# A change to a kernel

A Trainium2 kernel in raw Bass. Each change is traced through the code before it is run; then its result is given, and at the end why.

## The reference

~~~python
import numpy as np
import jax
import jax.numpy as jnp
def _softmax(x, axis=-1):
    return jax.nn.softmax(x, axis=axis)
def _gelu(x):
    return jax.nn.gelu(x, approximate=True)
def _silu(x):
    return jax.nn.silu(x)
def _sigmoid(x):
    return jax.nn.sigmoid(x)
def _layernorm(x, axis=-1, eps=1e-05):
    m = jnp.mean(x, axis=axis, keepdims=True)
    v = jnp.var(x, axis=axis, keepdims=True)
    return (x - m) / jnp.sqrt(v + eps)
def _scatter_add(tgt, idx, src, axis=0):
    return tgt.at[idx].add(src)
def _segment_sum(src, seg, n):
    return jax.ops.segment_sum(src, seg, n)
kernel_name = 'mk_adj_resnorm_d2_adj_r2_c2de1d'
def setup_inputs(seed: int=0):
    np.random.seed(seed)
    _w = jnp.asarray
    def _rec_inputs():
        import jax
        import jax.numpy as jnp
        _gk = jax.random.key(seed)
        x = 7.22e-05 + 1 * jax.random.normal(jax.random.fold_in(_gk, 1), (128, 64, 512), jnp.float32)
        _a = jax.random.bernoulli(jax.random.fold_in(_gk, 2), 0.0625, (64, 64))
        _a = jnp.logical_or(_a, jnp.swapaxes(_a, -1, -2))
        _a = jnp.logical_or(_a, jnp.eye(64, dtype=bool))
        _af = _a.astype(jnp.float32)
        adj = _af
        return (x, adj)
    x, adj = _rec_inputs()
    def _L0_gnn_setup():
        import jax, jax.numpy as jnp
        import numpy as np
        EPS = 1e-08
        def _row_stochastic_causal(A, causal_mask):
            A = A * causal_mask
            deg = jnp.maximum(A.sum(axis=-1, keepdims=True), EPS)
            return A / deg
        key = jax.random.key(seed)
        k = jax.random.split(key, 5)
        B, N, D = (4, 1024, 512)
        s = 1.0 / np.sqrt(D)
        h = jax.random.normal(k[0], (B, N, D), dtype=jnp.float32)
        W_lang = jax.random.normal(k[1], (D, D), dtype=jnp.float32) * s
        W_grav = jax.random.normal(k[2], (D, D), dtype=jnp.float32) * s
        W_V = jax.random.normal(k[3], (D, D), dtype=jnp.float32) * s
        W_O = jax.random.normal(k[4], (D, D), dtype=jnp.float32) * s
        causal_mask = jnp.tril(jnp.ones((N, N), dtype=jnp.float32))
        gate_logit = jnp.zeros((), jnp.float32)
        log_sigma = jnp.zeros((), jnp.float32)
        return {'h': h, 'causal_mask': causal_mask, 'W_lang': W_lang, 'W_grav': W_grav, 'W_V': W_V, 'W_O': W_O, 'gate_logit': gate_logit, 'log_sigma': log_sigma}
    _L0_gnn_all = _L0_gnn_setup()
    _L0_gnn_in = {k: v for k, v in _L0_gnn_all.items() if k in ('W_lang', 'W_grav', 'W_V', 'W_O', 'gate_logit', 'log_sigma')}
    del _L0_gnn_all
    def _L1_gnn_setup():
        import jax, jax.numpy as jnp
        import numpy as np
        DIM = 199
        K_HOP = 3
        def _khop_support(n, k):
            A = np.eye(n, dtype=np.float64)
            idx = np.arange(n)
            A[idx, (idx + 1) % n] = 1.0
            A[(idx + 1) % n, idx] = 1.0
            S = np.linalg.matrix_power(A, k)
            return (S > 0).astype(np.float32)
        key = jax.random.key(seed)
        kx, kk = jax.random.split(key)
        batch, n, f = (128, DIM, 512)
        x = jax.random.normal(kx, (batch, n, f), dtype=jnp.float32)
        support = jnp.asarray(_khop_support(n, K_HOP))
        limit = float(np.sqrt(6.0 / (n + n)))
        kernel = jax.random.uniform(kk, (n, n), minval=-limit, maxval=limit, dtype=jnp.float32)
        bias = jnp.zeros((f,), dtype=jnp.float32)
        return {'x': x, 'support': support, 'kernel': kernel, 'bias': bias}
    _L1_gnn_all = _L1_gnn_setup()
    _L1_gnn_in = {k: v for k, v in _L1_gnn_all.items() if k in ('bias',)}
    del _L1_gnn_all
    return {'x': x, 'adj': adj, 'L0_gnn_W_lang': _L0_gnn_in['W_lang'], 'L0_gnn_W_grav': _L0_gnn_in['W_grav'], 'L0_gnn_W_V': _L0_gnn_in['W_V'], 'L0_gnn_W_O': _L0_gnn_in['W_O'], 'L0_gnn_gate_logit': _L0_gnn_in['gate_logit'], 'L0_gnn_log_sigma': _L0_gnn_in['log_sigma'], 'L1_gnn_bias': _L1_gnn_in['bias']}
def reference(x, adj, L0_gnn_W_lang, L0_gnn_W_grav, L0_gnn_W_V, L0_gnn_W_O, L0_gnn_gate_logit, L0_gnn_log_sigma, L1_gnn_bias):
    import jax
    import jax.numpy as jnp
    def _L0_gnn_ref(h, causal_mask, W_lang, W_grav, W_V, W_O, gate_logit, log_sigma):
        import jax, jax.numpy as jnp
        import numpy as np
        EPS = 1e-08
        def _row_stochastic_causal(A, causal_mask):
            A = A * causal_mask
            deg = jnp.maximum(A.sum(axis=-1, keepdims=True), EPS)
            return A / deg
        z_l = jnp.einsum('bnd,ed->bne', h, W_lang)
        z_g = jnp.einsum('bnd,ed->bne', h, W_grav)
        v = jnp.einsum('bnd,ed->bne', h, W_V)
        N = h.shape[-2]
        not_eye = 1.0 - jnp.eye(N, dtype=h.dtype)
        zn = z_l / jnp.maximum(jnp.linalg.norm(z_l, axis=-1, keepdims=True), EPS)
        A_l = jnp.maximum(jnp.einsum('bnd,bmd->bnm', zn, zn), 0.0) * not_eye
        sq = jnp.sum(z_g * z_g, axis=-1, keepdims=True)
        d2 = jnp.maximum(sq + jnp.swapaxes(sq, -1, -2) - 2.0 * jnp.einsum('bnd,bmd->bnm', z_g, z_g), 0.0)
        sigma = jnp.exp(log_sigma)
        A_g = jnp.exp(-d2 / (2.0 * sigma * sigma)) * not_eye
        K_l = _row_stochastic_causal(A_l, causal_mask)
        K_g = _row_stochastic_causal(A_g, causal_mask)
        w_l = jax.nn.sigmoid(gate_logit)
        K = w_l * K_l + (1.0 - w_l) * K_g
        out = jnp.einsum('bnm,bmd->bnd', K, v)
        return jnp.einsum('bnd,ed->bne', out, W_O)
    def _L1_gnn_ref(x, support, kernel, bias):
        import jax, jax.numpy as jnp
        import numpy as np
        DIM = 199
        K_HOP = 3
        def _khop_support(n, k):
            A = np.eye(n, dtype=np.float64)
            idx = np.arange(n)
            A[idx, (idx + 1) % n] = 1.0
            A[(idx + 1) % n, idx] = 1.0
            S = np.linalg.matrix_power(A, k)
            return (S > 0).astype(np.float32)
        W = support * kernel
        out = jnp.einsum('bnf,nm->bmf', x, W)
        out = out + bias
        return out
    x = _layernorm(x + _L0_gnn_ref(x, adj, L0_gnn_W_lang, L0_gnn_W_grav, L0_gnn_W_V, L0_gnn_W_O, L0_gnn_gate_logit, L0_gnn_log_sigma), axis=-1)
    x = _layernorm(x + _L1_gnn_ref(x, adj, adj, L1_gnn_bias), axis=-1)
    return x
_drawn_inputs = setup_inputs
def setup_inputs(seed=0):
    import zlib
    import numpy as np
    out = dict(_drawn_inputs(seed))
    spreads = {'L1_gnn_bias': (0.0, 0.1)}
    factors = {}
    for name, (base, spread) in spreads.items():
        noise = np.random.default_rng([zlib.crc32(name.encode()), seed]).standard_normal(out[name].shape)
        drawn = base * np.exp(spread * noise) if base else spread * noise
        out[name] = jnp.asarray(drawn.astype(out[name].dtype))
    for name, factor in factors.items():
        out[name] = (out[name] * factor).astype(out[name].dtype)
    return out
~~~

## The kernel

This version passes the check below. Parts that the changes do not touch are left out, as marked.

~~~python
from contextlib import ExitStack
import concourse.bass as bass
from concourse import mybir
GRAPHS, NODES, DIM = 128, 64, 512
PART = 128
TOKENS = GRAPHS * NODES
BLOCK = 512
NB = TOKENS // BLOCK
TPB = BLOCK // PART
DC = DIM // PART
TRI = DC * (DC + 1) // 2
FILLS = 2 * DC + TPB
RING = 4
SQUARE = 32
QUADRANTS = PART // SQUARE
WARM_UP = 8
EPS = 1e-8
LN_EPS = 1e-5
STEPS = ("TURN_A TURN_B SUM_1 SUM_2 SUM_3 SUM_4 SUM_5 SUM_6 SUM_7 SUM DIAG SQ SQ_MAX GRAV_ROWS DIAG_R COS_ROWS "
         "DIAG_LO DIST COS A_LANG A_GRAV DEG DEG_MAX DEG_INV FACTOR SCALED K_SUM K_TURNED").split()
ATTN_STEPS = len(STEPS)
(TURN_B, SUM, DIAG, SQ, SQ_MAX, GRAV_ROWS, DIAG_R, COS_ROWS, DIAG_LO, DIST, COS, A_GRAV, DEG, DEG_MAX,
 DEG_INV, FACTOR, SCALED, K_SUM, K_TURNED) = (STEPS.index(name) + 1 for name in (
     "TURN_B SUM DIAG SQ SQ_MAX GRAV_ROWS DIAG_R COS_ROWS DIAG_LO DIST COS A_GRAV DEG DEG_MAX DEG_INV "
     "FACTOR SCALED K_SUM K_TURNED").split())
def tri(i, j):
    return (i * DC - i * (i - 1) // 2 + (j - i)) * PART
def build(nc, x, xT, adj, w_lang, w_grav, w_v, w_oT, gate, log_sigma, bias, consts, out):
    fp32, fp32r = mybir.dt.float32, mybir.dt.float32r
    ALU, ACT, AX = mybir.AluOpType, mybir.ActivationFunctionType, mybir.AxisListType
    x_blk = x.rearrange("(s t p) d -> s p t d", t=TPB, p=PART)
    out_blk = out.rearrange("(s t p) d -> s p t d", t=TPB, p=PART)
    with ExitStack() as ctx:
        def sb(name, shape, dt=fp32):
            return ctx.enter_context(nc.sbuf_tensor(name, shape, dt))
        def sem(name):
            return ctx.enter_context(nc.semaphore(name))
# ... lines 38 to 49 left out
        turned = sb("turned", [PART, TPB, 2, NODES])
        S = sb("S", [PART, 2, TPB, NODES])
        D = sb("D", [PART, 2, TPB, NODES])
        D_hi = sb("D_hi", [PART, 2, TPB, NODES], fp32r)
        D_lo = sb("D_lo", [PART, 2, TPB, NODES], fp32r)
        same_r = sb("same_r", [PART, PART], fp32r)
        K = sb("K", [PART, TPB, NODES])
        K_turned = sb("K_turned", [PART, TPB, NODES])
        KT = sb("KT", [PART, TPB, PART])
# ... lines 59 to 64 left out
        w_stage = sb("w_stage", [PART, DC, DIM])
        h1_full = w_stage
        o_last = hT
        W1 = sb("W1", [PART, PART])
        W1_hi = sb("W1_hi", [PART, PART], fp32r)
        W1_lo = sb("W1_lo", [PART, PART], fp32r)
        cst = sb("cst", [PART, PART + NODES])
        same = cst[:, 0:PART]
        eye = cst[:, PART:PART + NODES]
        adj2 = sb("adj2", [PART, NODES])
        mask = sb("mask", [PART, NODES])
        bias_b = sb("bias_b", [PART, DIM])
        bias_hi = sb("bias_hi", [1, DIM], fp32r)
        bias_lo = sb("bias_lo", [1, DIM], fp32r)
        ones = sb("ones", [1, PART], fp32r)
        scal = sb("scal", [PART, 2])
        gain = sb("gain", [PART, 2, TPB])
        wtmp = sb("wtmp", [PART, 4])
        neg_c = sb("neg_c", [PART, 1])
        sq = sb("sq", [PART, 2, TPB])
        rq = sb("rq", [PART, TPB])
        rn = sb("rn", [PART, TPB])
        deg = sb("deg", [PART, 2, TPB])
        anchor = sb("anchor", [PART, 1])
        minus_half = sb("minus_half", [PART, TPB])
# ... lines 90 to 97 left out
        ring = [ctx.enter_context(nc.psum_tensor(f"ring{b}", [PART, BLOCK], fp32))
                for b in range(RING)]
        lowp = ctx.enter_context(nc.psum_tensor("lowp", [PART, TPB, 2, PART], fp32))
        highp = ctx.enter_context(nc.psum_tensor("highp", [PART, 2, BLOCK], fp32))
        low2 = lowp[:, :, :, :].rearrange("p (b t) w n -> p b (t w n)", b=2)
        high2 = highp[:, :, :]
        bcast = low2[:, 0, :].rearrange("p (w t n) -> p w t n", w=2, t=TPB)
        mix_bank = [low2[:, 0, :], low2[:, 1, :], high2[:, 0, :], high2[:, 1, :]]
        w_loaded = [sem(f"w_loaded{n}") for n in range(4 * DC)]
        small_loaded = sem("small_loaded")
# ... lines 108 to 114 left out
        dve_setup = sem("dve_setup")
# ... lines 116 to 120 left out
        proj_lo = sem("proj_lo")
        gram_filled = sem("gram_filled")
        attn_step = sem("attn_step")
        diag_hi_ready = sem("diag_hi_ready")
        rnorm_ready = sem("rnorm_ready")
        bcast_filled = sem("bcast_filled")
        exp_ready = sem("exp_ready")
        kt_diag = sem("kt_diag")
        kt_off = sem("kt_off")
# ... lines 130 to 138 left out
        mix_taken = sem("mix_taken")
# ... lines 140 to 143 left out
        SMALL_LOADS = 6
# ... lines 145 to 147 left out
        def ge(eng, semaphore, value):
            if not isinstance(value, int) or value > 0:
                eng.wait_ge(semaphore, value)
        def live(s, back):
            return not isinstance(s, int) or 0 <= s - back < NB
        def pipeline(eng, iteration):
            iteration(0, 0)
            iteration(1, 1)
            with eng.Fori(1, NB // 2 - 1) as i:
                iteration(2 * i, 0)
                iteration(2 * i + 1, 1)
            for s in range(NB - 2, NB + 2):
                iteration(s, s % 2)
# ... lines 161 to 164 left out
            dst = KT[q * SQUARE:(q + 1) * SQUARE, :, m * SQUARE:(m + 1) * SQUARE]
            src = K_turned[m * SQUARE:(m + 1) * SQUARE, :, q % 2 * SQUARE:(q % 2 + 1) * SQUARE]
            return dst, src
        def is_last(k):
            return isinstance(k, int) and k == NB - 1
        HALF = TPB // 2
        LAST_H1 = 2 * TPB * (NB - 1)
        block = ctx.enter_context(nc.Block())
        @block.sync
        def _(sp):
            def load_weight(n, w):
                for c in range(DC):
                    sp.dma_start(w_raw[n][:, c, :], w[c * PART:(c + 1) * PART, :])\
                        .then_inc(w_loaded[n * DC + c], 16)
            load_weight(0, w_lang)
            load_weight(1, w_grav)
            load_weight(2, w_v)
            sp.dma_start(hT[:, :, :], xT[0]).then_inc(hT_loaded, 16)
            load_weight(3, w_oT)
            sp.dma_start(cst[:, :], consts).then_inc(small_loaded, 16)
            for g in range(2):
                sp.dma_start(adj2[g * NODES:(g + 1) * NODES, :], adj).then_inc(small_loaded, 16)
            sp.dma_start(bias_b[:, :], bias.to_broadcast([PART, DIM])).then_inc(small_loaded, 16)
            sp.dma_start(scal[:, 0:1], gate.to_broadcast([PART, 1])).then_inc(small_loaded, 16)
            sp.dma_start(scal[:, 1:2], log_sigma.to_broadcast([PART, 1])).then_inc(small_loaded, 16)
            sp.wait_ge(hT_lo_ready, 1)
            sp.dma_start(hT[:, :, :], xT[1]).then_inc(hT_loaded, 16)
            def iteration(s, p):
                if live(s, 2) and is_last(s - 2):
                    for t in range(TPB):
                        if t < TPB - 1:
                            sp.wait_ge(out_ready, TPB * (s - 2) + t + 1)
                        else:
                            sp.wait_ge(out_ready_dve, 1)
                        sp.dma_start(out_blk[s - 2, :, t, :], o_last[:, t, :]).then_inc(out_stored, 16)
                elif live(s, 2):
                    sp.wait_ge(out_ready, TPB * (s - 1))
                    sp.dma_start(out_blk[s - 2], o[:, :, :]).then_inc(out_stored, 16)
                if live(s, -2):
                    sp.wait_ge(hT_lo_ready, s + 2)
                    sp.dma_start(hT[:, :, :], xT[s + 2]).then_inc(hT_loaded, 16)
                if live(s, 0):
                    if isinstance(s, int) and s == 0:
                        sp.wait_ge(w_lo_ready, 3 * DC)
                    else:
                        sp.wait_ge(ky_taken, TPB * s)
                    sp.dma_start(h[:, :, :], x_blk[s]).then_inc(h_loaded, 16)
            pipeline(sp, iteration)
            sp.wait_ge(out_stored, 16 * (NB - 1 + TPB))
        @block.tensor
        def _(pe):
            def three_pass(dst, terms, done, start=True, stop=True):
                last = None
                for n, (a_hi, a_lo, b_hi, b_lo) in enumerate(terms):
                    pe.matmul(dst, a_hi, b_hi, start=(start and n == 0), stop=False)
                    pe.matmul(dst, a_hi, b_lo, start=False, stop=False)
                    last = pe.matmul(dst, a_lo, b_hi, start=False, stop=(stop and n == len(terms) - 1))
                if done is not None:
                    last.then_inc(done, 1)
# ... lines 224 to 262 left out
            def value_tile(s, p, t):
                if isinstance(s, int) and s == 0 and t == 0:
                    pe.wait_ge(proj_lo, 5 * DC)
                n = 2 * DC + t
                ge(pe, proj_lo, fills_before(s, n) - RING + 1)
                sl = slice(t * PART, (t + 1) * PART)
                three_pass(ring[n % RING][:, :],
                           [(hT_hi[p][:, c, sl], hT_lo[p][:, c, sl], MT_hi[:, c, :], MT_lo[:, c, :])
                            for c in range(DC)], proj_filled)
# ... lines 272 to 289 left out
            def mix_tile(k, t):
                if is_last(k):
                    pe.wait_ge(h1_lo_dve, t + 1)
                else:
                    pe.wait_ge(h1_lo_ready, TPB * k + t + 1)
                three_pass(mix_bank[t],
                           [(W1_hi[:, :], W1_lo[:, :], h1_hi[:, t, :], h1_lo[:, t, :])], mix_filled,
                           start=not is_last(k))
            def broadcast_diagonals(s):
                ge(pe, mix_taken, TPB * (s - 1) + 1)
                pe.wait_ge(attn_step, ATTN_STEPS * s + DIAG_LO)
                pe.matmul(bcast, same_r[:, :], D_hi[:, :, :, :], start=True, stop=False)
                pe.matmul(bcast, same_r[:, :], D_lo[:, :, :, :], start=False, stop=True)\
                    .then_inc(bcast_filled, 1)
            def iteration(s, p):
                cur, prev = live(s, 0), live(s, 1)
                if cur:
                    pe.wait_ge(hT_lo_ready, s + 1)
                    for j in range(DC):
                        project(s, p, 0, j)
                    project(s, p, 1, 0)
                    project(s, p, 1, 1)
                    project(s, p, 1, 2)
                    project(s, p, 1, 3)
                if isinstance(s, int) and s == 0:
                    value_weights()
                    pe.wait_ge(dve_setup, 8)
                if prev:
                    attend_tile(s - 1, 0)
                    attend_tile(s - 1, 1)
                if cur:
                    gram_tile(s, p, 0)
                if prev:
                    attend_tile(s - 1, 2)
                if cur:
                    gram_tile(s, p, 1)
                if prev:
                    attend_tile(s - 1, 3)
                if cur:
                    gram_tile(s, p, 2)
                    gram_tile(s, p, 3)
                if is_last(s):
                    value_tile(s, p, 0)
                    value_tile(s, p, 1)
                    pe.wait_ge(attn_step, ATTN_STEPS * s + SUM)
                    mix_tile(s - 1, 0)
                    mix_tile(s - 1, 1)
                    value_tile(s, p, 2)
                    broadcast_diagonals(s)
                    mix_tile(s - 1, 2)
                    mix_tile(s - 1, 3)
                    value_tile(s, p, 3)
                elif is_last(s - 1):
                    for t in range(TPB):
                        if t >= 2:
                            pe.wait_ge(ky_taken, TPB * (s - 1) + t + 1)
                        pe.matmul(mix_bank[t], ones[:, :], bias_hi[:, :], start=True, stop=False)
                        pe.matmul(mix_bank[t], ones[:, :], bias_lo[:, :], start=False, stop=False)
                    for t in range(TPB):
                        mix_tile(s - 1, t)
                elif cur:
                    value_tile(s, p, 0)
                    value_tile(s, p, 1)
                    if prev:
                        pe.wait_ge(attn_step, ATTN_STEPS * s + SUM)
                        mix_tile(s - 1, 0)
                        mix_tile(s - 1, 1)
                    value_tile(s, p, 2)
                    if prev:
                        mix_tile(s - 1, 2)
                        mix_tile(s - 1, 3)
                    value_tile(s, p, 3)
                    broadcast_diagonals(s)
            pipeline(pe, iteration)
        @block.scalar
        def _(act):
            def split_weight(n):
                for c in range(DC):
                    act.wait_ge(w_loaded[n * DC + c], 16)
                    act.activation(w_hi[n][:, c, :], w_raw[n][:, c, :], ACT.Copy).then_inc(w_hi_ready, 1)
            def split_hT(k, p):
                act.wait_ge(hT_loaded, 16 * (k + 1))
# ... lines 372 to 398 left out
            def iteration(s, p):
                cur, prev, prev2 = live(s, 0), live(s, 1), live(s, 2)
                def h1_hi_tile(t):
                    norm_tile(0, t, h1_hi[:, t, :], r[:, t, :], h1_ready)
                def h1_tile(t):
                    if prev:
                        if t == 0:
                            act.wait_ge(ln_step[0], 4 * s)
                        h1_hi_tile(t)
                        norm_tile(0, t, r[:, t, :], r[:, t, :], h1_ready)
# ... lines 409 to 411 left out
                def take_y(t):
                    if cur:
                        take_hi(s, 2 * DC + t, y_hi[:, t, :])
# ... lines 415 to 447 left out
                if isinstance(s, int) and s == 0:
                    for i in range(DC):
                        act.wait_ge(proj_filled, 4 * DC + i + 1)
                        act.activation(MT_hi[:, i, :], ring[i % RING][:, :], ACT.Copy).then_inc(act_setup, 1)
                def diagonals_hi():
                    act.wait_ge(attn_step, ATTN_STEPS * s + DIAG_R)
                    act.activation(D_hi[:, :, :, :], D[:, :, :, :], ACT.Copy).then_inc(diag_hi_ready, 1)
                def exponentials():
                    act.wait_ge(attn_step, ATTN_STEPS * s + DIST)
                    act.activation(S[:, 1, :, :], S[:, 1, :, :], ACT.Exp, scale=neg_c[:, 0:1])\
                        .then_inc(exp_ready, 1)
                if is_last(s):
                    h1_tile(0)
                    h1_tile(1)
                    h1_tile(2)
                    diagonals_hi()
                    take_y(0)
                    h1_tile(3)
                    take_y(1)
                    take_y(2)
                    exponentials()
                    take_y(3)
                elif is_last(s - 1):
                    for half in range(2):
# ... lines 472 to 476 left out
                elif cur:
# ... lines 478 to 480 left out
                    h1_tile(2)
                    h1_tile(3)
                    take_y(1)
                    diagonals_hi()
                    take_y(2)
                    take_y(3)
                    exponentials()
            act.wait_ge(dve_setup, 9)
            pipeline(act, iteration)
        @block.vector
        def _(dve):
# ... lines 492 to 499 left out
            def small_constants():
                dve.wait_ge(small_loaded, 16 * SMALL_LOADS)
                dve.wait_ge(pool_setup, 3)
                dve.tensor_tensor(mask[:, :], adj2[:, :], eye, ALU.mult).then_inc(dve_setup, 1)
                dve.wait_ge(dve_setup, 1)
                dve.tensor_tensor(mask[:, :], adj2[:, :], mask[:, :], ALU.subtract).then_inc(dve_setup, 1)
                dve.tensor_tensor(adj2[:, :], adj2[:, :], adj2[:, :], ALU.mult).then_inc(dve_setup, 1)
                dve.wait_ge(dve_setup, 3)
                dve.tensor_copy(same_r[:, :], same)
                dve.tensor_scalar(ones[:, :], same[0:1, :], 0.0, 1.0, ALU.mult, ALU.add)
                dve.tensor_copy(bias_hi[:, :], bias_b[0:1, :]).then_inc(dve_setup, 1)
                for g in range(2):
                    rows = slice(g * NODES, (g + 1) * NODES)
                    dve.tensor_tensor(W1[rows, rows], adj2[rows, :], cst[rows, PART:PART + NODES],
                                      ALU.add).then_inc(dve_setup, 1)
                dve.wait_ge(dve_setup, 6)
                dve.tensor_tensor(bias_lo[:, :], bias_b[0:1, :], bias_hi[:, :].bitcast(fp32), ALU.subtract)
                dve.tensor_copy(W1_hi[:, :], W1[:, :]).then_inc(dve_setup, 1)
                dve.wait_ge(dve_setup, 7)
                dve.tensor_tensor(W1_lo[:, :], W1[:, :], W1_hi[:, :].bitcast(fp32), ALU.subtract)\
                    .then_inc(dve_setup, 1)
# ... lines 521 to 547 left out
            setup_taken = taken
            def take_lo(s, n, dst, hi):
                dve.wait_ge(proj_hi, FILLS * s + n + 1)
                dve.tensor_tensor(dst, ring[n % RING][:, :], hi.bitcast(fp32), ALU.subtract)\
                    .then_inc(proj_lo, 1)
            eye_b = eye.unsqueeze(1).to_broadcast([PART, 2 * TPB, NODES])
            eye_t = eye.unsqueeze(1).to_broadcast([PART, TPB, NODES])
            mask_t = mask[:, :].unsqueeze(1).to_broadcast([PART, TPB, NODES])
            def over_cols(v):
                return v.unsqueeze(2).to_broadcast([PART, v.shape[1], NODES])
            S_all = S[:, :, :, :].rearrange("p w t n -> p (w t) n")
            D_all = D[:, :, :, :].rearrange("p w t n -> p (w t) n")
            sq_all = sq[:, :, :].rearrange("p w t -> p (w t)")
            deg_all = deg[:, :, :].rearrange("p w t -> p (w t)")
            gain_all = gain[:, :, :].rearrange("p w t -> p (w t)")
            def iteration(s, p):
                cur, prev, prev2 = live(s, 0), live(s, 1), live(s, 2)
                def attn(k, step):
                    dve.wait_ge(attn_step, ATTN_STEPS * k + step)
                def take_u(n):
                    if cur:
                        take_lo(s, n, UT_lo[:, n % DC, n // DC, :], UT_hi[:, n % DC, n // DC, :])
                def take_y(t):
                    if cur:
                        take_lo(s, 2 * DC + t, y_lo[:, t, :], y_hi[:, t, :])
                def statistics(n, t, src):
                    dve.bn_stats(st[n][:, t, :], src).then_inc(stat[n], 1)
# ... lines 575 to 588 left out
                def add_bias(t):
                    if prev:
                        if t == 0:
                            ge(dve, out_stored, 16 * (s - 1))
                        dve.wait_ge(mix_filled, TPB * (s - 1) + t + 1)
                        dve.tensor_tensor(o[:, t, :], mix_bank[t], bias_b[:, :], ALU.add)\
                            .then_inc(mix_taken, 1)
                def out_statistics(t):
                    if prev:
                        dve.wait_ge(mix_taken, TPB * (s - 1) + t + 1)
                        statistics(1, t, o[:, t, :])
                def attention_weights(k):
                    attn(k, COS)
                    dve.scalar_tensor_tensor(S[:, 0, :, :], S[:, 0, :, :], 0.0, mask_t, ALU.max, ALU.mult)\
                        .then_inc(attn_step, 1)
                    dve.wait_ge(exp_ready, k + 1)
                    dve.scalar_tensor_tensor(S[:, 1, :, :], S[:, 1, :, :], 1.0, mask_t, ALU.min, ALU.mult)\
                        .then_inc(attn_step, 1)
                    attn(k, A_GRAV)
                    dve.reduce_sum(deg_all, S_all, AX.X).then_inc(attn_step, 1)
                    attn(k, DEG)
                    dve.tensor_scalar(deg_all, deg_all, EPS, None, ALU.max).then_inc(attn_step, 1)
                    attn(k, DEG_MAX)
                    dve.reciprocal(deg_all, deg_all).then_inc(attn_step, 1)
                    attn(k, DEG_INV)
                    dve.tensor_tensor(deg_all, deg_all, gain_all, ALU.mult).then_inc(attn_step, 1)
                    attn(k, FACTOR)
                    dve.tensor_tensor(S_all, S_all, over_cols(deg_all), ALU.mult).then_inc(attn_step, 1)
                def turn_weights(k):
                    attn(k, SCALED)
                    dve.tensor_tensor(K[:, :, :], S[:, 0, :, :], S[:, 1, :, :], ALU.add).then_inc(attn_step, 1)
                    attn(k, K_SUM)
                    dve.transpose(K_turned[:, :, :], K[:, :, :]).then_inc(attn_step, 1)
                    attn(k, K_TURNED)
                    for q in range(QUADRANTS):
                        dst, src = kt_square(q, q ^ 1)
                        dve.tensor_copy(dst, src).then_inc(kt_off, 1)
# ... lines 626 to 702 left out
                def gram():
                    dve.wait_ge(gram_filled, s + 1)
                    for g in range(2):
                        rows = slice(g * NODES, (g + 1) * NODES)
                        dve.transpose(turned[rows, :, :, :], lowp[rows, :, :, rows]).then_inc(attn_step, 1)
                    attn(s, TURN_B)
                    for q in range(QUADRANTS):
                        g, rows = q // 2, slice(q * SQUARE, (q + 1) * SQUARE)
                        for c in range(2):
                            mirror = slice((2 * g + c) * SQUARE, (2 * g + c + 1) * SQUARE)
                            cols, turned_cols = slice(c * SQUARE, (c + 1) * SQUARE), slice(
                                q % 2 * SQUARE, (q % 2 + 1) * SQUARE)
                            dve.tensor_tensor(S[rows, :, :, cols].rearrange("p w t n -> p t w n"),
                                              lowp[rows, :, :, mirror], turned[mirror, :, :, turned_cols],
                                              ALU.add).then_inc(attn_step, 1)
                    attn(s, SUM)
                    dve.tensor_tensor(D_all, S_all, eye_b, ALU.mult).then_inc(attn_step, 1)
                    attn(s, DIAG)
                    dve.reduce_sum(sq_all, D_all, AX.X).then_inc(attn_step, 1)
                    attn(s, SQ)
                    dve.tensor_scalar(rq[:, :], sq[:, 0, :], EPS * EPS, None, ALU.max)\
                        .then_inc(attn_step, 1)
                    dve.scalar_tensor_tensor(S[:, 1, :, :], S[:, 1, :, :], -2.0, over_cols(sq[:, 1, :]),
                                             ALU.mult, ALU.add).then_inc(attn_step, 1)
                def scale_rows():
                    dve.wait_ge(rnorm_ready, s + 1)
                    dve.tensor_tensor(D[:, 0, :, :], eye_t, over_cols(rn[:, :]), ALU.mult)\
                        .then_inc(attn_step, 1)
                    dve.tensor_tensor(S[:, 0, :, :], S[:, 0, :, :], over_cols(rn[:, :]), ALU.mult)\
                        .then_inc(attn_step, 1)
                def diagonals_rest():
                    dve.wait_ge(diag_hi_ready, s + 1)
                    dve.tensor_tensor(D_lo[:, :, :, :], D[:, :, :, :], D_hi[:, :, :, :].bitcast(fp32),
                                      ALU.subtract).then_inc(attn_step, 1)
                def scale_columns():
                    dve.wait_ge(bcast_filled, s + 1)
                    attn(s, COS_ROWS)
                    dve.tensor_tensor(S[:, 1, :, :], bcast[:, 1, :, :], S[:, 1, :, :], ALU.add)\
                        .then_inc(attn_step, 1)
                    dve.tensor_tensor(S[:, 0, :, :], bcast[:, 0, :, :], S[:, 0, :, :], ALU.mult)\
                        .then_inc(attn_step, 1)
                if is_last(s):
                    gram()
                    scale_rows()
                    add_bias(0)
                    diagonals_rest()
                    take_y(0)
                    take_y(1)
                    take_y(2)
                    scale_columns()
                    add_bias(1)
                    add_bias(2)
                    add_bias(3)
                    attention_weights(s)
                    turn_weights(s)
                    take_y(3)
                    out_statistics(0)
                elif is_last(s - 1):
                    def mix_statistics(t):
# ... lines 762 to 764 left out
                elif cur:
                    gram()
                    take_y(0)
                    scale_rows()
                    take_y(1)
                    add_bias(0)
                    add_bias(1)
                    diagonals_rest()
                    take_y(2)
                    add_bias(2)
                    add_bias(3)
                    out_statistics(0)
                    scale_columns()
                    take_y(3)
                    attention_weights(s)
            pipeline(dve, iteration)
        @block.gpsimd
        def _(pool):
            pool.memset(W1[:, :], 0.0).then_inc(pool_setup, 1)
            pool.memset(KT[:, :, :], 0.0).then_inc(pool_setup, 1)
            pool.memset(minus_half[:, :], -0.5).then_inc(pool_setup, 1)
            pool.memset(minus_one[:, :], -1.0).then_inc(pool_setup, 1)
            pool.memset(ln_eps[:, :], LN_EPS).then_inc(pool_setup, 1)
            pool.wait_ge(pool_setup, 5)
            def split_hT(k, p):
                pool.wait_ge(hT_hi_ready, k + 1)
                pool.tensor_tensor(hT_lo[p][:, :, :], hT[:, :, :], hT_hi[p][:, :, :].bitcast(fp32),
                                   ALU.subtract).then_inc(hT_lo_ready, 1)
            def norm_factors(n, k, tiles=range(TPB), part=0):
                sl = slice(tiles[0], tiles[-1] + 1)
                step = 4 * k + 4 * part
                pool.wait_ge(stat[n], 2 * TPB * k + 2 * len(tiles) * (part + 1))
                pool.tensor_tensor(var_e[n][:, sl], mv[n][:, sl, 1], ln_eps[:, sl], ALU.add)\
                    .then_inc(ln_step[n], 1)
                pool.tensor_tensor(neg_m[n][:, sl], mv[n][:, sl, 0], minus_one[:, sl], ALU.mult)\
                    .then_inc(ln_step[n], 1)
                pool.wait_ge(ln_step[n], step + 2)
                pool.tensor_tensor(rstd[n][:, sl], var_e[n][:, sl], minus_half[:, sl], ALU.pow)\
                    .then_inc(ln_step[n], 1)
                pool.wait_ge(ln_step[n], step + 3)
                pool.tensor_tensor(shift[n][:, sl], neg_m[n][:, sl], rstd[n][:, sl], ALU.mult)\
                    .then_inc(ln_step[n], 1)
            def norm_halves(n, k):
                for half in range(2):
                    norm_factors(n, k, range(half * HALF, (half + 1) * HALF), half)
            def iteration(s, p):
                cur, prev, prev2 = live(s, 0), live(s, 1), live(s, 2)
                def h1_rest(t):
                    if prev and not is_last(s - 1):
                        pool.wait_ge(h1_ready, 2 * (TPB * (s - 1) + t + 1))
                        pool.tensor_tensor(h1_lo[:, t, :], r[:, t, :], h1_hi[:, t, :].bitcast(fp32),
                                           ALU.subtract).then_inc(h1_lo_ready, 1)
                if prev2 and is_last(s - 2):
                    norm_halves(1, s - 2)
                elif prev2:
                    norm_factors(1, s - 2)
                if live(s, -1):
                    split_hT(s + 1, 1 - p)
                if prev and is_last(s - 1):
                    norm_halves(0, s - 1)
                elif prev:
                    norm_factors(0, s - 1)
                def inverse_norms():
                    pool.wait_ge(attn_step, ATTN_STEPS * s + SQ_MAX)
                    pool.tensor_tensor(rn[:, :], rq[:, :], minus_half[:, :], ALU.pow)\
                        .then_inc(rnorm_ready, 1)
                h1_rest(0)
                h1_rest(1)
                if cur:
                    inverse_norms()
                h1_rest(2)
                h1_rest(3)
            split_hT(0, 0)
            pipeline(pool, iteration)
def kernel(x, adj, L0_gnn_W_lang, L0_gnn_W_grav, L0_gnn_W_V, L0_gnn_W_O, L0_gnn_gate_logit,
           L0_gnn_log_sigma, L1_gnn_bias):
    import numpy as np
    import concourse.bacc as bacc
    from concourse.bass_utils import run_bass_kernel_spmd
    x = np.ascontiguousarray(x).reshape(TOKENS, DIM)
    same = np.zeros((PART, PART), np.float32)
    for g in range(PART // NODES):
        same[g * NODES:(g + 1) * NODES, g * NODES:(g + 1) * NODES] = 1.0
    arrays = {
        "x": x,
        "xT": np.ascontiguousarray(x.reshape(NB, BLOCK, DC, PART).transpose(0, 3, 2, 1)),
# ... lines 851 to 855 left out
        "gate": np.asarray(L0_gnn_gate_logit).reshape(1, 1),
        "log_sigma": np.asarray(L0_gnn_log_sigma).reshape(1, 1),
        "bias": np.ascontiguousarray(L1_gnn_bias).reshape(1, DIM),
        "consts": np.concatenate(
            [same,
             np.concatenate([np.eye(NODES, dtype=np.float32)] * (PART // NODES))], axis=1),
    }
    nc = bacc.Bacc("TRN2", target_bir_lowering=False, num_devices=1)
    aps = {n: nc.dram_tensor(n, a.shape, mybir.dt.from_np(a.dtype), kind="ExternalInput").ap()
           for n, a in arrays.items()}
    aps["out"] = nc.dram_tensor("out", (TOKENS, DIM), mybir.dt.float32, kind="ExternalOutput").ap()
# ... lines 867 to 870 left out
~~~

## The check

Each version is built for the chip and then run in the instruction-level simulator with its race detector on. The run must end, and the outputs must be finite and agree with the reference within bounds. A version can fail by a data race, a semaphore race, a deadlock, NaN or inf, wrong values, a read of memory that it has not written, or a refusal by the build. The simulator fills memory that was never written with NaN and refuses most reads of bytes that still belong to an earlier tile.

## Change 1, to the kernel above

~~~diff
--- before.py
+++ after.py
@@ -16,16 +16,16 @@
 WARM_UP = 8
 EPS = 1e-8
 LN_EPS = 1e-5
-STEPS = ("TURN_A TURN_B SUM_1 SUM_2 SUM_3 SUM_4 SUM_5 SUM_6 SUM_7 SUM DIAG SQ SQ_MAX GRAV_ROWS DIAG_R COS_ROWS "
-         "DIAG_LO DIST COS A_LANG A_GRAV DEG DEG_MAX DEG_INV FACTOR SCALED K_SUM K_TURNED").split()
+STEPS = ("TURN_A TURN_B SUM_1 SUM_2 SUM_3 SUM_4 SUM_5 SUM_6 SUM_7 SUM DIAG SQ SQ_MAX GRAV_ROWS "
+         "SCALE_TURNED COS_ROWS DIST COS A_LANG A_GRAV DEG DEG_MAX DEG_INV FACTOR SCALED K_SUM K_TURNED").split()
 ATTN_STEPS = len(STEPS)
-(TURN_B, SUM, DIAG, SQ, SQ_MAX, GRAV_ROWS, DIAG_R, COS_ROWS, DIAG_LO, DIST, COS, A_GRAV, DEG, DEG_MAX,
+(TURN_B, SUM, DIAG, SQ, SQ_MAX, GRAV_ROWS, SCALE_TURNED, COS_ROWS, DIST, COS, A_GRAV, DEG, DEG_MAX,
  DEG_INV, FACTOR, SCALED, K_SUM, K_TURNED) = (STEPS.index(name) + 1 for name in (
-     "TURN_B SUM DIAG SQ SQ_MAX GRAV_ROWS DIAG_R COS_ROWS DIAG_LO DIST COS A_GRAV DEG DEG_MAX DEG_INV "
+     "TURN_B SUM DIAG SQ SQ_MAX GRAV_ROWS SCALE_TURNED COS_ROWS DIST COS A_GRAV DEG DEG_MAX DEG_INV "
      "FACTOR SCALED K_SUM K_TURNED").split())
 def tri(i, j):
     return (i * DC - i * (i - 1) // 2 + (j - i)) * PART
-def build(nc, x, xT, adj, w_lang, w_grav, w_v, w_oT, gate, log_sigma, bias, consts, out):
+def build(nc, x, xT, adj, w_lang, w_grav, w_v, w_oT, gate, log_sigma, bias, eyes, out):
     fp32, fp32r = mybir.dt.float32, mybir.dt.float32r
     ALU, ACT, AX = mybir.AluOpType, mybir.ActivationFunctionType, mybir.AxisListType
     x_blk = x.rearrange("(s t p) d -> s p t d", t=TPB, p=PART)
@@ -50,9 +50,8 @@
         turned = sb("turned", [PART, TPB, 2, NODES])
         S = sb("S", [PART, 2, TPB, NODES])
         D = sb("D", [PART, 2, TPB, NODES])
-        D_hi = sb("D_hi", [PART, 2, TPB, NODES], fp32r)
-        D_lo = sb("D_lo", [PART, 2, TPB, NODES], fp32r)
-        same_r = sb("same_r", [PART, PART], fp32r)
+        scale_turned = sb("scale_turned", [PART, 2, TPB, SQUARE])
+        scale_cols = sb("scale_cols", [PART, 2, TPB, NODES])
         K = sb("K", [PART, TPB, NODES])
         K_turned = sb("K_turned", [PART, TPB, NODES])
         KT = sb("KT", [PART, TPB, PART])
@@ -68,9 +67,7 @@
         W1 = sb("W1", [PART, PART])
         W1_hi = sb("W1_hi", [PART, PART], fp32r)
         W1_lo = sb("W1_lo", [PART, PART], fp32r)
-        cst = sb("cst", [PART, PART + NODES])
-        same = cst[:, 0:PART]
-        eye = cst[:, PART:PART + NODES]
+        eye = sb("eye", [PART, NODES])
         adj2 = sb("adj2", [PART, NODES])
         mask = sb("mask", [PART, NODES])
         bias_b = sb("bias_b", [PART, DIM])
@@ -81,9 +78,8 @@
         gain = sb("gain", [PART, 2, TPB])
         wtmp = sb("wtmp", [PART, 4])
         neg_c = sb("neg_c", [PART, 1])
-        sq = sb("sq", [PART, 2, TPB])
-        rq = sb("rq", [PART, TPB])
-        rn = sb("rn", [PART, TPB])
+        scale = sb("scale", [PART, 2, TPB])
+        sq_max = sb("sq_max", [PART, TPB])
         deg = sb("deg", [PART, 2, TPB])
         anchor = sb("anchor", [PART, 1])
         minus_half = sb("minus_half", [PART, TPB])
@@ -101,7 +97,6 @@
         highp = ctx.enter_context(nc.psum_tensor("highp", [PART, 2, BLOCK], fp32))
         low2 = lowp[:, :, :, :].rearrange("p (b t) w n -> p b (t w n)", b=2)
         high2 = highp[:, :, :]
-        bcast = low2[:, 0, :].rearrange("p (w t n) -> p w t n", w=2, t=TPB)
         mix_bank = [low2[:, 0, :], low2[:, 1, :], high2[:, 0, :], high2[:, 1, :]]
         w_loaded = [sem(f"w_loaded{n}") for n in range(4 * DC)]
         small_loaded = sem("small_loaded")
@@ -121,9 +116,9 @@
         proj_lo = sem("proj_lo")
         gram_filled = sem("gram_filled")
         attn_step = sem("attn_step")
-        diag_hi_ready = sem("diag_hi_ready")
+        scale_own = sem("scale_own")
+        scale_off = sem("scale_off")
         rnorm_ready = sem("rnorm_ready")
-        bcast_filled = sem("bcast_filled")
         exp_ready = sem("exp_ready")
         kt_diag = sem("kt_diag")
         kt_off = sem("kt_off")
@@ -165,6 +160,9 @@
             dst = KT[q * SQUARE:(q + 1) * SQUARE, :, m * SQUARE:(m + 1) * SQUARE]
             src = K_turned[m * SQUARE:(m + 1) * SQUARE, :, q % 2 * SQUARE:(q % 2 + 1) * SQUARE]
             return dst, src
+        def scale_square(q, m):
+            dst = scale_cols[q * SQUARE:(q + 1) * SQUARE, :, :, m % 2 * SQUARE:(m % 2 + 1) * SQUARE]
+            return dst, scale_turned[m * SQUARE:(m + 1) * SQUARE, :, :, :]
         def is_last(k):
             return isinstance(k, int) and k == NB - 1
         HALF = TPB // 2
@@ -181,7 +179,7 @@
             load_weight(2, w_v)
             sp.dma_start(hT[:, :, :], xT[0]).then_inc(hT_loaded, 16)
             load_weight(3, w_oT)
-            sp.dma_start(cst[:, :], consts).then_inc(small_loaded, 16)
+            sp.dma_start(eye[:, :], eyes).then_inc(small_loaded, 16)
             for g in range(2):
                 sp.dma_start(adj2[g * NODES:(g + 1) * NODES, :], adj).then_inc(small_loaded, 16)
             sp.dma_start(bias_b[:, :], bias.to_broadcast([PART, DIM])).then_inc(small_loaded, 16)
@@ -295,12 +293,6 @@
                 three_pass(mix_bank[t],
                            [(W1_hi[:, :], W1_lo[:, :], h1_hi[:, t, :], h1_lo[:, t, :])], mix_filled,
                            start=not is_last(k))
-            def broadcast_diagonals(s):
-                ge(pe, mix_taken, TPB * (s - 1) + 1)
-                pe.wait_ge(attn_step, ATTN_STEPS * s + DIAG_LO)
-                pe.matmul(bcast, same_r[:, :], D_hi[:, :, :, :], start=True, stop=False)
-                pe.matmul(bcast, same_r[:, :], D_lo[:, :, :, :], start=False, stop=True)\
-                    .then_inc(bcast_filled, 1)
             def iteration(s, p):
                 cur, prev = live(s, 0), live(s, 1)
                 if cur:
@@ -335,7 +327,6 @@
                     mix_tile(s - 1, 0)
                     mix_tile(s - 1, 1)
                     value_tile(s, p, 2)
-                    broadcast_diagonals(s)
                     mix_tile(s - 1, 2)
                     mix_tile(s - 1, 3)
                     value_tile(s, p, 3)
@@ -359,7 +350,6 @@
                         mix_tile(s - 1, 2)
                         mix_tile(s - 1, 3)
                     value_tile(s, p, 3)
-                    broadcast_diagonals(s)
             pipeline(pe, iteration)
         @block.scalar
         def _(act):
@@ -449,9 +439,11 @@
                     for i in range(DC):
                         act.wait_ge(proj_filled, 4 * DC + i + 1)
                         act.activation(MT_hi[:, i, :], ring[i % RING][:, :], ACT.Copy).then_inc(act_setup, 1)
-                def diagonals_hi():
-                    act.wait_ge(attn_step, ATTN_STEPS * s + DIAG_R)
-                    act.activation(D_hi[:, :, :, :], D[:, :, :, :], ACT.Copy).then_inc(diag_hi_ready, 1)
+                def scale_squares():
+                    act.wait_ge(attn_step, ATTN_STEPS * s + SCALE_TURNED)
+                    for q in range(QUADRANTS):
+                        dst, src = scale_square(q, q)
+                        act.activation(dst, src, ACT.Copy).then_inc(scale_own, 1)
                 def exponentials():
                     act.wait_ge(attn_step, ATTN_STEPS * s + DIST)
                     act.activation(S[:, 1, :, :], S[:, 1, :, :], ACT.Exp, scale=neg_c[:, 0:1])\
@@ -460,12 +452,12 @@
                     h1_tile(0)
                     h1_tile(1)
                     h1_tile(2)
-                    diagonals_hi()
                     take_y(0)
+                    scale_squares()
+                    exponentials()
                     h1_tile(3)
                     take_y(1)
                     take_y(2)
-                    exponentials()
                     take_y(3)
                 elif is_last(s - 1):
                     for half in range(2):
@@ -481,10 +473,10 @@
                     h1_tile(2)
                     h1_tile(3)
                     take_y(1)
-                    diagonals_hi()
+                    scale_squares()
+                    exponentials()
                     take_y(2)
                     take_y(3)
-                    exponentials()
             act.wait_ge(dve_setup, 9)
             pipeline(act, iteration)
         @block.vector
@@ -500,17 +492,16 @@
             def small_constants():
                 dve.wait_ge(small_loaded, 16 * SMALL_LOADS)
                 dve.wait_ge(pool_setup, 3)
-                dve.tensor_tensor(mask[:, :], adj2[:, :], eye, ALU.mult).then_inc(dve_setup, 1)
+                dve.tensor_tensor(mask[:, :], adj2[:, :], eye[:, :], ALU.mult).then_inc(dve_setup, 1)
                 dve.wait_ge(dve_setup, 1)
                 dve.tensor_tensor(mask[:, :], adj2[:, :], mask[:, :], ALU.subtract).then_inc(dve_setup, 1)
                 dve.tensor_tensor(adj2[:, :], adj2[:, :], adj2[:, :], ALU.mult).then_inc(dve_setup, 1)
                 dve.wait_ge(dve_setup, 3)
-                dve.tensor_copy(same_r[:, :], same)
-                dve.tensor_scalar(ones[:, :], same[0:1, :], 0.0, 1.0, ALU.mult, ALU.add)
+                dve.tensor_scalar(ones[:, :], w_stage[0:1, 0, 0:PART], 0.0, 1.0, ALU.mult, ALU.add)
                 dve.tensor_copy(bias_hi[:, :], bias_b[0:1, :]).then_inc(dve_setup, 1)
                 for g in range(2):
                     rows = slice(g * NODES, (g + 1) * NODES)
-                    dve.tensor_tensor(W1[rows, rows], adj2[rows, :], cst[rows, PART:PART + NODES],
+                    dve.tensor_tensor(W1[rows, rows], adj2[rows, :], eye[rows, :],
                                       ALU.add).then_inc(dve_setup, 1)
                 dve.wait_ge(dve_setup, 6)
                 dve.tensor_tensor(bias_lo[:, :], bias_b[0:1, :], bias_hi[:, :].bitcast(fp32), ALU.subtract)
@@ -550,14 +541,13 @@
                 dve.wait_ge(proj_hi, FILLS * s + n + 1)
                 dve.tensor_tensor(dst, ring[n % RING][:, :], hi.bitcast(fp32), ALU.subtract)\
                     .then_inc(proj_lo, 1)
-            eye_b = eye.unsqueeze(1).to_broadcast([PART, 2 * TPB, NODES])
-            eye_t = eye.unsqueeze(1).to_broadcast([PART, TPB, NODES])
+            eye_b = eye[:, :].unsqueeze(1).to_broadcast([PART, 2 * TPB, NODES])
             mask_t = mask[:, :].unsqueeze(1).to_broadcast([PART, TPB, NODES])
             def over_cols(v):
                 return v.unsqueeze(2).to_broadcast([PART, v.shape[1], NODES])
             S_all = S[:, :, :, :].rearrange("p w t n -> p (w t) n")
             D_all = D[:, :, :, :].rearrange("p w t n -> p (w t) n")
-            sq_all = sq[:, :, :].rearrange("p w t -> p (w t)")
+            scale_all = scale[:, :, :].rearrange("p w t -> p (w t)")
             deg_all = deg[:, :, :].rearrange("p w t -> p (w t)")
             gain_all = gain[:, :, :].rearrange("p w t -> p (w t)")
             def iteration(s, p):
@@ -718,43 +708,43 @@
                     attn(s, SUM)
                     dve.tensor_tensor(D_all, S_all, eye_b, ALU.mult).then_inc(attn_step, 1)
                     attn(s, DIAG)
-                    dve.reduce_sum(sq_all, D_all, AX.X).then_inc(attn_step, 1)
+                    dve.reduce_sum(scale_all, D_all, AX.X).then_inc(attn_step, 1)
                     attn(s, SQ)
-                    dve.tensor_scalar(rq[:, :], sq[:, 0, :], EPS * EPS, None, ALU.max)\
+                    dve.tensor_scalar(sq_max[:, :], scale[:, 0, :], EPS * EPS, None, ALU.max)\
                         .then_inc(attn_step, 1)
-                    dve.scalar_tensor_tensor(S[:, 1, :, :], S[:, 1, :, :], -2.0, over_cols(sq[:, 1, :]),
+                    dve.scalar_tensor_tensor(S[:, 1, :, :], S[:, 1, :, :], -2.0, over_cols(scale[:, 1, :]),
                                              ALU.mult, ALU.add).then_inc(attn_step, 1)
                 def scale_rows():
                     dve.wait_ge(rnorm_ready, s + 1)
-                    dve.tensor_tensor(D[:, 0, :, :], eye_t, over_cols(rn[:, :]), ALU.mult)\
+                    dve.transpose(scale_turned[:, :, :, :].rearrange("p w t n -> p (w t) n"),
+                                  scale_all.unsqueeze(2).to_broadcast([PART, 2 * TPB, SQUARE]))\
                         .then_inc(attn_step, 1)
-                    dve.tensor_tensor(S[:, 0, :, :], S[:, 0, :, :], over_cols(rn[:, :]), ALU.mult)\
+                    dve.tensor_tensor(S[:, 0, :, :], S[:, 0, :, :], over_cols(scale[:, 0, :]), ALU.mult)\
                         .then_inc(attn_step, 1)
-                def diagonals_rest():
-                    dve.wait_ge(diag_hi_ready, s + 1)
-                    dve.tensor_tensor(D_lo[:, :, :, :], D[:, :, :, :], D_hi[:, :, :, :].bitcast(fp32),
-                                      ALU.subtract).then_inc(attn_step, 1)
                 def scale_columns():
-                    dve.wait_ge(bcast_filled, s + 1)
+                    attn(s, SCALE_TURNED)
+                    for q in range(QUADRANTS):
+                        dst, src = scale_square(q, q ^ 1)
+                        dve.tensor_copy(dst, src).then_inc(scale_off, 1)
+                    dve.wait_ge(scale_off, QUADRANTS * (s + 1))
+                    dve.wait_ge(scale_own, QUADRANTS * (s + 1))
                     attn(s, COS_ROWS)
-                    dve.tensor_tensor(S[:, 1, :, :], bcast[:, 1, :, :], S[:, 1, :, :], ALU.add)\
+                    dve.tensor_tensor(S[:, 1, :, :], scale_cols[:, 1, :, :], S[:, 1, :, :], ALU.add)\
                         .then_inc(attn_step, 1)
-                    dve.tensor_tensor(S[:, 0, :, :], bcast[:, 0, :, :], S[:, 0, :, :], ALU.mult)\
+                    dve.tensor_tensor(S[:, 0, :, :], scale_cols[:, 0, :, :], S[:, 0, :, :], ALU.mult)\
                         .then_inc(attn_step, 1)
                 if is_last(s):
                     gram()
                     scale_rows()
+                    take_y(0)
+                    scale_columns()
                     add_bias(0)
-                    diagonals_rest()
-                    take_y(0)
                     take_y(1)
-                    take_y(2)
-                    scale_columns()
-                    add_bias(1)
-                    add_bias(2)
-                    add_bias(3)
                     attention_weights(s)
                     turn_weights(s)
+                    for t in range(1, TPB):
+                        add_bias(t)
+                    take_y(2)
                     take_y(3)
                     out_statistics(0)
                 elif is_last(s - 1):
@@ -766,17 +756,19 @@
                     gram()
                     take_y(0)
                     scale_rows()
+                    gram()
+                    take_y(0)
+                    scale_rows()
+                    scale_columns()
                     take_y(1)
                     add_bias(0)
                     add_bias(1)
-                    diagonals_rest()
                     take_y(2)
+                    attention_weights(s)
                     add_bias(2)
                     add_bias(3)
                     out_statistics(0)
-                    scale_columns()
                     take_y(3)
-                    attention_weights(s)
             pipeline(dve, iteration)
         @block.gpsimd
         def _(pool):
@@ -826,7 +818,7 @@
                     norm_factors(0, s - 1)
                 def inverse_norms():
                     pool.wait_ge(attn_step, ATTN_STEPS * s + SQ_MAX)
-                    pool.tensor_tensor(rn[:, :], rq[:, :], minus_half[:, :], ALU.pow)\
+                    pool.tensor_tensor(scale[:, 0, :], sq_max[:, :], minus_half[:, :], ALU.pow)\
                         .then_inc(rnorm_ready, 1)
                 h1_rest(0)
                 h1_rest(1)
@@ -842,9 +834,6 @@
     import concourse.bacc as bacc
     from concourse.bass_utils import run_bass_kernel_spmd
     x = np.ascontiguousarray(x).reshape(TOKENS, DIM)
-    same = np.zeros((PART, PART), np.float32)
-    for g in range(PART // NODES):
-        same[g * NODES:(g + 1) * NODES, g * NODES:(g + 1) * NODES] = 1.0
     arrays = {
         "x": x,
         "xT": np.ascontiguousarray(x.reshape(NB, BLOCK, DC, PART).transpose(0, 3, 2, 1)),
@@ -856,9 +845,7 @@
         "gate": np.asarray(L0_gnn_gate_logit).reshape(1, 1),
         "log_sigma": np.asarray(L0_gnn_log_sigma).reshape(1, 1),
         "bias": np.ascontiguousarray(L1_gnn_bias).reshape(1, DIM),
-        "consts": np.concatenate(
-            [same,
-             np.concatenate([np.eye(NODES, dtype=np.float32)] * (PART // NODES))], axis=1),
+        "eyes": np.concatenate([np.eye(NODES, dtype=np.float32)] * (PART // NODES)),
     }
     nc = bacc.Bacc("TRN2", target_bir_lowering=False, num_devices=1)
     aps = {n: nc.dram_tensor(n, a.shape, mybir.dt.from_np(a.dtype), kind="ExternalInput").ap()
~~~

### Trace

1. The hunks in order.
 - STEPS: DIAG_R and DIAG_LO leave, SCALE_TURNED enters. ATTN_STEPS goes from 28 to 27.
 - The build argument `consts` becomes `eyes`.
 - SBUF: `D_hi`, `D_lo`, `same_r` leave; `scale_turned` [128,2,4,32] and `scale_cols` [128,2,4,64] enter.
 - `cst` becomes `eye`; `sq`, `rq`, `rn` become `scale` and `sq_max`.
 - The PSUM view `bcast` (first bank of `lowp`) leaves.
 - Semaphores: `diag_hi_ready` and `bcast_filled` leave; `scale_own` and `scale_off` enter.
 - The helper `scale_square` is new. The load of `eye` replaces that of `cst`.
 - PE: `broadcast_diagonals` and both calls leave.
 - ACT: `diagonals_hi` becomes `scale_squares`; `exponentials()` moves earlier.
 - `small_constants`: `ones` now reads `w_stage`; the others read `eye`.
 - DVE: `gram`, `scale_rows` and `scale_columns` are rewritten; `diagonals_rest` leaves.
 - DVE last branch is reordered. DVE `elif cur` branch gains `gram()`, `take_y(0)`, `scale_rows()`, `scale_columns()` after the context lines `gram()`, `take_y(0)`, `scale_rows()`.
 - Pool: `inverse_norms` writes `scale[:, 0, :]`. The host drops `same` and passes `eyes`.

2. Step count for one block. `gram` gives 2 transposes, 8 sums (4 quadrants times 2), then DIAG, SQ, SQ_MAX, GRAV_ROWS: 14. `scale_rows` gives SCALE_TURNED = 15 and COS_ROWS = 16. `scale_columns` gives DIST = 17 and COS = 18. `attention_weights` gives A_LANG, A_GRAV, DEG, DEG_MAX, DEG_INV, FACTOR, SCALED: 25. K_SUM and K_TURNED make 27. One pass of each function therefore matches ATTN_STEPS = 27.

3. SBUF and loads. `D_hi` and `D_lo` held 2048 bytes each per partition and `same_r` 512; `scale_turned` takes 1024 and `scale_cols` 2048. Space shrinks. The number of small loads is 1 + 2 + 1 + 1 + 1 = 6, equal to `SMALL_LOADS`.

4. `ones` is computed as `w_stage[0:1, 0, 0:PART]` times 0 plus 1. Would that be NaN if `w_stage` were unwritten? The definition of `w_raw` and the lines around the call of `small_constants` are left out, so the writer and its wait cannot be established. No verdict rests on this.

5. New operands. The transpose in `scale_rows` reads `scale_all` broadcast to [128, 8, 32] and writes [128, 8, 32], fp32, in SBUF. Each 32-column group becomes a 32×32 block whose row holds the 32 partition values, so every row of a quadrant has that quadrant's values along columns. `scale_square(q, m)` places quadrant m's row at columns `m % 2 * 32`. With m = q on ACT and m = q ^ 1 on DVE, q = 0 fills columns 0–31 and 32–63, q = 1 fills 32–63 and 0–31, and q = 2, 3 do likewise. All 64 columns of all partitions get a writer. The values are right for a single pass.

6. Waits of a single pass. `scale_columns` waits `scale_off` at 4(s+1) and `scale_own` at 4(s+1), and both get four increments per block. ACT waits `ATTN_STEPS * s + SCALE_TURNED` before it reads `scale_turned`. Moving `exponentials()` ahead of `take_y(2)` makes ACT wait for DIST, which DVE reaches before needing y(2). In the normal branch DVE needs only y(0) before DIST, and ACT takes `take_y(1)` first. No cycle appears in the visible lines.

7. The `elif cur` branch of DVE as it stands after the hunk: `gram()`, `take_y(0)`, `scale_rows()`, `gram()`, `take_y(0)`, `scale_rows()`, `scale_columns()`. Are the first three really retained, or does the diff move them? They are context lines, and the header counts 17 old lines and 19 new: three removals and five additions. So the trio executes twice per block, for every s from 0 to NB-2.

8. Trip s = 0 in numbers. The first trio brings `attn_step` to 16. The second `gram` waits `gram_filled >= 1`, already true. Its two transposes write `turned` and bring the count to 17 and 18. Then `attn(s, TURN_B)` asks for 2, true since the first pass. The sums at once read `turned[mirror, ...]`, which the second transposes may still be writing. The Trainium skill's Vector page says the drain does not make a same-engine read-after-write safe. The needed value would be 18, but the code waits for 2. The same holds further on: `attn(s, SUM)` asks for 10, `attn(s, DIAG)` for 11 and `attn(s, SQ)` for 12, so `D_all` and `scale_all` are read behind stale waits.

9. Does anything across engines also collide, in case same-engine accesses were held in order? ACT's `scale_squares` at s = 0 waits for 15, met by the first transpose of `scale_turned`, and then reads all four quadrants. The second `scale_rows` waits only `rnorm_ready >= 1`, already met by Pool's single increment, and writes `scale_turned` again. DVE waits on `scale_own` only later, in `scale_columns`. No line orders ACT's reads before this second write.

10. ACT's `exponentials` waits for 17. The second pass's first transpose of `turned` supplies exactly 16 + 1 = 17. ACT may then read and write `S[:, 1, :, :]` in place, while the second `gram` writes the same bytes of `S` in its eight sums and again in `scalar_tensor_tensor`. Nothing orders these writes. The real DIST would be increment 33.

11. The second `take_y(0)` waits `proj_hi >= 9`, already met, reads `ring[0]`, rewrites `y_lo[:, 0, :]` and increments `proj_lo` again. FILLS is 12, so `proj_lo` now runs one ahead per block, and PE's `ge(pe, proj_lo, fills_before(s, n) - RING + 1)` can release a ring bank while its last reader is still at work. The body of `fills_before` is left out, but the surplus increment is visible.

12. Could the surplus cause a hang first? Every wait here is a `wait_ge`, and extra increments only let waits pass sooner. After s = 0 the count is 27 + 16 - 2 = 41 without K_SUM and K_TURNED, which belong to the next block's left-out lines. Pool's wait at s = 1 for 27 + 13 = 40 would already pass, so `scale[:, 0, :]` would be rewritten early: a further disorder, and no stop. Could it count as a semaphore race? `attn_step` is incremented by DVE alone, so the visible fault is unordered memory access, not competing incrementers.

13. The last branch calls `gram()` and `scale_rows()` once, so the duplication hits blocks 0 to NB-2 only. That is enough, since block 0 comes first.

14. Weighing. The wait values for `turned`, `D_all` and `scale_all` in the second pass are stale on every schedule, and ACT's reads of `scale_turned` and in-place exponential on `S` lack any order against DVE's second pass. These are met in block 0, before any output is stored. Wrong values would follow later, as the double use of an inverse norm as input and the early waits show, but the detector should report unordered accesses first. The forecast is a data race.

Verdict before the run: it fails with a data race (chance of passing: 2 in 100).

### Result

The version produced NaN or inf.

~~~text
NonfiniteError: dt.float32@S_set+256:[[512, 128], [1, 256]]_acted has 512 nonfinite elements, 1.5625%
~~~

## Trying a fix

Steps 7 and 10 found it. `S_set+256` is `S[:, 1, :, :]`; its 512 nonfinite elements of 32768 match 128 partitions times 4 tiles, likely the diagonals, exponentiated before `scale_columns` added the column term. The repair must run the repeated trio once per block.

~~~diff
--- before.py
+++ after.py
@@ -757,7 +757,4 @@
                     take_y(0)
                     scale_rows()
-                    gram()
-                    take_y(0)
-                    scale_rows()
                     scale_columns()
                     take_y(1)
~~~

With the trio once, `attn_step` 17 is again the first write of `scale_columns`, so the exponential reads completed distances, and `proj_lo` gains 12 per block. The normal and last branches show no wait cycle in printed lines. The remaining risk is the read of `w_stage` for `ones`, whose writer and wait are left out, and the earlier `attention_weights`. These look covered, so a pass is likely. Chance of passing: 88 in 100.

The patched version passed the check.

The patched version passed, which confirms the repeated trio as the fault; it was not run on a chip. The patch cures it and gives up no part of the change. The forecast calls count 17 "the first write of `scale_columns`"; that is its first write to `S`, since the copies into `scale_cols` come first and raise `scale_off`. That the left-out lines cover `w_stage` was a guess, though the run passed.

## Why change 1 failed

A wait for a step number names a stage of the data only while each block raises `attn_step` exactly `ATTN_STEPS` times, in the order of `STEPS`; before the change each function ran once per block. Here the first transpose of the second `gram` supplies count 17 and releases the exponential before `scale_columns` has added the column term. After GRAV_ROWS a diagonal element is -2·sq + sq = -sq. The lines that compute `neg_c` are left out, but by the reference the factor is -0.5 at `log_sigma` 0. With sq near 512, `ACT.Exp` gives about exp(256), beyond fp32. By the code alone, a chip's wait would pass early too.

The trace in hindsight. Step 10 had the mechanism but stopped at the missing order and never evaluated what `ACT.Exp` would read. Step 14 then assumed that the detector would speak first and that wrong values would follow later, without asking whether they stay finite. The printed `scalar_tensor_tensor` with `-2.0` and `over_cols(scale[:, 1, :])`, `scale=neg_c[:, 0:1]` and the size of the inputs, with the reference's formula for `A_g`, were enough to foresee the overflow.

Step 14 also counts the stale same-engine waits of step 8 among what the detector would report first; the message reports a nonfinite value instead. It misnames a value fault as "the double use of an inverse norm as input". In block 0 the second `gram` rebuilds `S` from `lowp`, and the second `reduce_sum` puts raw squares in `scale[:, 0, :]`. The second `scale_rows` can use these, since `rnorm_ready >= 1` is already met. The counts 33, 41 and 40 hold, and so does the surplus `proj_lo` increment of step 11.

To carry over. When an edit repeats a block that increments a step-numbered semaphore, find which waits, on any engine and in later blocks too, the surplus increments release early, then compute what the released instructions read at that moment; an unfinished argument to an exponential may overflow before any race is reported.
